# A change to a kernel

A Trainium2 kernel in raw Bass. Each change is traced through the code before it is run; then its result is given, and at the end why.

## The inputs

From the reference program:

~~~python
kernel_name = 'mk_adaln_d2_jaxref_r8_f4f94f'
~~~

The reference program's inputs, by name, type and shape:

~~~text
L0_attn_hidden_states: float32 [8, 512, 128]
L0_attn_Wq: float32 [128, 1024]
L0_attn_Wk: float32 [128, 256]
L0_attn_Wv: float32 [128, 256]
L0_attn_Wo: float32 [1024, 128]
L0_ffn_gate_w: float32 [8, 128]
L0_ffn_w1: float32 [8, 128, 512]
L0_ffn_w2: float32 [8, 512, 128]
L0_c: float32 [8, 128]
L0_wmod: float32 [128, 768]
L1_attn_w_q: float32 [128, 128]
L1_attn_w_k: float32 [128, 128]
L1_attn_w_v: float32 [128, 128]
L1_attn_w_o: float32 [128, 128]
L1_attn_rel_emb: float32 [65, 8]
L1_ffn_W1: float32 [8, 128, 512]
L1_ffn_b1: float32 [8, 512]
L1_ffn_W2: float32 [8, 512, 128]
L1_ffn_b2: float32 [8, 128]
L1_ffn_Wr: float32 [128, 8]
L1_ffn_br: float32 [8]
L1_c: float32 [8, 128]
L1_wmod: float32 [128, 768]
~~~

## The kernel

This version passes the check below. Parts that the changes do not touch are left out, as marked.

~~~python
from contextlib import ExitStack
import concourse.bass as bass
import numpy as np
from concourse import mybir
F32 = mybir.dt.float32
BF16 = mybir.dt.bfloat16
ALU = mybir.AluOpType
ACT = mybir.ActivationFunctionType
AX = mybir.AxisListType
P = 128
B, S, D = 8, 512, 128
NT = S // P
BANK = 512
H0, KV0, HD0 = 16, 4, 64
PAIRS = H0 // 2
H1, HD1 = 16, 8
RMAX = 32
CH = 16
NCH = P // CH
GRP = 4
# ... lines 21 to 23 left out
HALF = 4
# ... lines 25 to 27 left out
BAND_W = BAND_E0 + P
NU = H0 // GRP * NT
AUX, CTX = 6, 7
BACKS = 4
# ... lines 32 to 38 stand in the diff
        self.engine, self.seen = engine, {}
    def wait_ge(self, sem, value):
        if value > self.seen.get(sem.name, 0):
            self.engine.wait_ge(sem, value)
            self.seen[sem.name] = value
# ... lines 44 to 46 left out
    def mark(self, ins):
        self.n += 1
        ins.then_inc(self.sem, 1)
    def wait(self):
        self.waits.wait_ge(self.sem, self.n)
class Step:
    def __init__(self, kind, **of):
        self.kind = kind
        self.of = of
        self.aux = self.pool = self.n = None
# ... lines 57 to 59 left out
    def __init__(self, aux=0, pool=0):
        self.steps, self.aux, self.pool, self.count = [], aux, pool, {}
    def add(self, kind, aux=0, pool=0, **of):
        s = Step(kind, **of)
        s.aux, s.n = self.aux, self.count.get(kind, 0)
        self.aux += aux
        self.pool += pool
        s.pool = self.pool
        self.count[kind] = s.n + 1
        self.steps.append(s)
        return s
# ... lines 71 to 80 left out
def shape_constants():
# ... lines 82 to 84 left out
    out = {
        "rope0": np.stack([np.tile(c0, (P // HD0, 1)), np.tile(s0, (P // HD0, 1))], 1),
        "rope1": np.stack([np.tile(c1, (P // HD1, 1)), np.tile(s1, (P // HD1, 1))], 1),
        "ident": np.eye(P, dtype=np.float32),
        "causal": np.where(p[:, None] <= p[None, :], 0.0, NEG).astype(np.float32),
        "chunk_mask": (p[None, :] % CH == p[:, None] // HD1).astype(np.float32),
# ... lines 91 to 105 stand in the diff
    return out
def band_index():
    i = np.arange(CH)[:, None]
    e = np.arange(BAND_W)[None, :] - BAND_E0
    return np.clip(e - i, -RMAX, 0) + RMAX
def build(nc, t, out):
    ctx = ExitStack()
    with ctx:
        def sb(name, shape, dt=F32):
            return ctx.enter_context(nc.sbuf_tensor(name, shape, dt))
        def semaphore(name):
            return ctx.enter_context(nc.semaphore(name))
        psum = ctx.enter_context(nc.psum_tensor("psum", [P, 8, BANK], F32))
# ... lines 119 to 123 left out
        ident = sb("ident", [P, P])
        ident_bf = sb("ident_bf", [P, P], BF16)
        neg_ident = sb("neg_ident", [P, P], BF16)
        ones_bf = sb("ones_bf", [P, P], BF16)
        causal = sb("causal", [P, P], BF16)
# ... lines 129 to 134 left out
        colmax = sb("colmax", [P, 2, BANK])
# ... lines 136 to 138 left out
        rope_a = sb("rope_a", [P, 2, S])
        rope_b = sb("rope_b", [P, 2, S])
        raw = sb("raw", [P, 2, S])
        ctx_sum = sb("ctx_sum", [P, 2, 2, BANK])
# ... lines 143 to 154 left out
        def carve(shape, restart=False):
            if restart:
                Arena.at = 0
            n = int(np.prod(shape))
            a = arena[:, Arena.at:Arena.at + n]
            Arena.at += n
            assert Arena.at <= ARENA, Arena.at
            names = "abcd"[:len(shape)]
            if len(shape) == 1:
                return a
            return a.rearrange(f"p ({' '.join(names)}) -> p {' '.join(names)}",
                               **{k: v for k, v in zip(names, shape)})
# ... lines 167 to 169 left out
        ctxT = carve([PAIRS, S])
# ... lines 171 to 197 left out
        parts = [a[:, :, :].rearrange("p a s -> p (a s)").bitcast(BF16)[:, 0:3 * S].rearrange("p (c s) -> p c s", c=3)
                 for a in (rope_b, raw)]
# ... lines 200 to 206 stand in the diff
        band_T = carve([NCH + 2, P])
# ... lines 208 to 215 stand in the diff
        ctx1T = carve([S])
        gm = [carve([BANK]), rope_b[:, 1, :]]
# ... lines 218 to 225 stand in the diff
        small = raw[:, 1, :]
        wr, br_row, keep = small[:, 0:E], small[:, E:2 * E], small[:, 2 * E:2 * E + NT * E]
# ... lines 228 to 234 left out
        b1 = carve([E, FC])
        b2 = carve([D])
# ... lines 237 to 261 stand in the diff
        order = Order(pool=4)
        add = order.add
        st_of, centered, normed_h, tokened = {}, {}, {}, {}
        projected, rotated, value_of, out_of, routed, late_of = {}, {}, {}, {}, {}, {}
        cm_at, cm_counts = {}, {"v": 0, "a": 0}
# ... lines 267 to 273 stand in the diff
                L, what, b, i, z = (p[k] for k in ("L", "what", "b", "i", "z"))
                n_pool = (4 if what == "key" else 5) if L else (2 if what == "key" else 1)
# ... lines 276 to 324 left out
        def attention(L, order_of_units, side, end):
            first_unit = len(units)
            st = []
            for b in range(B):
                for g, i, k0 in order_of_units:
                    u = {"L": L, "b": b, "g": g, "i": i, "k0": k0, "n": len(units), "m": len(st)}
# ... lines 331 to 342 stand in the diff
            def maxima(u):
                u["maxima"] = add("maxima", aux=1, u=u)
            def values(u):
                n_aux = 0
                if L and u["m"] % 2:
# ... lines 348 to 354 stand in the diff
                finish_rotations()
            scores(st[0])
# ... lines 357 to 385 left out
        def spread_steps(side, steps, first, last):
            for k, f in enumerate(steps):
                side.setdefault(first + k * (last - first + 1) // len(steps), []).append(f)
# ... lines 389 to 391 left out
        first, rest0 = prepare0(0)
# ... lines 393 to 395 left out
        side = {-1: first + [all_x, lambda: add("constant_parts", pool=3)]}
# ... lines 397 to 452 left out
        def prepare1(b):
            def make(what):
                project(1, what, b, 0)
            return [lambda: tokens(1, "a", b), lambda: stat(1, "a", b), lambda: center(1, "a", b),
                    lambda: norm(1, "a", b), lambda: make("key"), lambda: make("query")]
# ... lines 458 to 461 left out
        for b in range(B):
# ... lines 463 to 466 left out
                add("back", b=b, x=x)
            for f in ahead[b:b + 1]:
# ... lines 469 to 492 stand in the diff
        barrier()
        def before2(b):
# ... lines 495 to 497 left out
        side = {}
# ... lines 499 to 520 left out
        UNITS = B * NU
        constants_of = [s for s in order.steps if s.kind == "constant_parts"]
# ... lines 523 to 533 stand in the diff
        mod_exp, silu_ready, mod_full, mod_ready, consts_ready = (
            semaphore(n) for n in ("mod_exp", "silu_ready", "mod_full", "mod_ready", "consts_ready"))
        aux_full, aux_drained, pool_done, dve_chain = (
            semaphore(n) for n in ("aux_full", "aux_drained", "pool_done", "dve_chain"))
        x_full, x_loaded, moments_ready, normed, rot_a, swapped, key_rest = (
            semaphore(n) for n in ("x_full", "x_loaded", "moments_ready", "normed", "rot_a", "swapped", "key_rest"))
        scored, colmax_dve, colmax_act, diag_ready, shifted, prob_ready, ctx_full, ctx_drained, recip, folded = (
            semaphore(n) for n in ("scored", "colmax_dve", "colmax_act", "diag_ready", "shifted", "prob_ready",
                                   "ctx_full", "ctx_drained", "recip", "folded"))
        colmax_ready = {"v": colmax_dve, "a": colmax_act}
        r_shift, r_exp, router_done, e_shift, e_exp, rw_ready = (
            semaphore(n) for n in ("r_shift", "r_exp", "router_done", "e_shift", "e_exp", "rw_ready"))
        split_cast, parts_cast, onehot_ready, gathered, xin_done, gate_full, gate_done = (
            semaphore(n) for n in ("split_cast", "parts_cast", "onehot_ready", "gathered", "xin_done", "gate_full",
                                   "gate_done"))
# ... lines 549 to 558 stand in the diff
        def stack_value(b):
            return 16 * 6 * (b // 2 + 1)
        def drained(s):
            return s.aux + 1
# ... lines 563 to 573 left out
        with nc.Block() as block:
            @block.sync
            def _(sp):
# ... lines 577 to 597 left out
                sp.dma_start(gate, t["gateT"]).then_inc(d_wo, 16)
                for s in order.steps:
                    if s.kind == "barrier":
                        meet_all(sp, s)
                        if s.n == 0:
                            sp.dma_start(iota, t["iota"]).then_inc(d_iota, 16)
                            sp.dma_start(iota_col, t["iota_col"]).then_inc(d_iota, 16)
                            sp.dma_start(w1, t["L0_w1"].rearrange("e d f -> d e f")).then_inc(d_ff0, 16)
# ... lines 606 to 612 stand in the diff
                            sp.dma_start(w1, t["L1_W1"].rearrange("e d f -> d e f")).then_inc(d_ff1, 16)
                            sp.dma_start(w2, t["L1_W2"].rearrange("e (c p) d -> p e c d", p=P)).then_inc(d_ff1, 16)
                            sp.dma_start(wr, t["Wr"]).then_inc(d_router, 16)
                            sp.dma_start(keep, t["keep"]).then_inc(d_router, 16)
                            sp.dma_start(br_row, t["br"].rearrange("(a e) -> a e", a=1).partition_broadcast(P)).then_inc(
                                d_router, 16)
                        else:
                            sp.dma_start(b1, t["b1"]).then_inc(d_w2, 16)
                            sp.dma_start(b2[0:E, :], t["b2"]).then_inc(d_w2, 16)
                    elif s.kind == "rotated" and s["L"]:
# ... lines 623 to 628 stand in the diff
                            w.wait_ge(y_done, 2 * E)
                        else:
                            w.wait_ge(scored, UNITS + (b - 1) * NU)
                        for r, pp in enumerate(parts_of):
                            row = 64 * (b % 2) + HD1 * r
# ... lines 634 to 639 stand in the diff
                        sp.dma_start(out_v[:, b * NT:(b + 1) * NT, :], out_tok[:, b % 2, :, :]).then_inc(d_out[b], 16)
                for b in range(B):
                    sp.wait_ge(d_out[b], 16)
            @block.tensor
            def _(pe):
                w = Waits(pe)
                def mm(o, lhsT, rhs, start, stop=True):
                    return pe.matmul(o, lhsT, rhs, start=start, stop=stop, skip_group_check=True)
# ... lines 648 to 668 left out
                for s in order.steps:
# ... lines 670 to 711 left out
                    elif k == "scores":
                        u = s["u"]
                        L, b, g, i, k0, n = (u[x] for x in ("L", "b", "g", "i", "k0", "n"))
# ... lines 715 to 717 left out
                        if L == 0:
# ... lines 719 to 728 left out
                            mm(psum[:, k0 + i, :], ident_bf[:, :],
                               causal[:, :].unsqueeze(1).to_broadcast([P, GRP, P]), False).then_inc(scored, 1)
                        else:
# ... lines 732 to 757 stand in the diff
                        z = u["n"] % 2
# ... lines 759 to 781 left out
                    elif k == "values":
# ... lines 783 to 785 left out
                        w.wait_ge(prob_ready, n + 1)
# ... lines 787 to 808 stand in the diff
                    elif k == "out_proj":
                        b, i = s["b"], s["i"]
                        w.wait_ge(pool_done, late_of[0, b, 3, i].pool)
                        w.wait_ge(d_wo, WO)
# ... lines 813 to 821 left out
                    elif k == "sel_load":
                        half = s["half"]
                        rows = HALF * E
# ... lines 825 to 909 left out
                    elif k == "value1":
                        b = s["b"]
                        w.wait_ge(d_w1, W1)
                        w.wait_ge(aux_drained, max(s.aux, drained(normed_h[1, "a", b])))
                        for n in range(NT):
# ... lines 915 to 932 stand in the diff
                        w.wait_ge(d_router, 48)
                        w.wait_ge(aux_drained, max(s.aux, drained(normed_h[1, "f", b])))
# ... lines 935 to 990 left out
            def _(act):
# ... lines 992 to 994 left out
                for s in order.steps:
# ... lines 996 to 1034 left out
                    elif k == "exp":
                        u = s["u"]
                        k0, i, n = u["k0"], u["i"], u["n"]
# ... lines 1038 to 1041 left out
                    elif k == "values" and s["u"]["L"] == 0:
                        u = s["u"]
                        g, n = u["g"], u["n"]
                        zp = n % 2
                        rows = slice(64 * (g % 2), 64 * (g % 2) + 64)
                        w.wait_ge(ctx_full, n + 1)
                        if n >= 4 and not g % 2:
                            w.wait_ge(pool_done, late_of[0, by_n[n - 2]["b"], by_n[n - 2]["g"], by_n[n - 2]["i"]].pool)
                        act.copy(ctx_sum[rows, 0, zp, :], psum[0:64, CTX, :])
                        act.copy(ctx_sum[rows, 1, zp, :], psum[64:128, CTX, :]).then_inc(ctx_drained, 1)
# ... lines 1052 to 1064 stand in the diff
                        w.wait_ge(aux_full, s.aux + 1)
                        act.copy(gexp[:, :, :], psum[:, AUX, 0:NT * E].rearrange("p (n e) -> p n e", n=NT)).then_inc(
# ... lines 1067 to 1120 left out
            def _(dve):
# ... lines 1122 to 1153 left out
                for s in order.steps:
# ... lines 1155 to 1186 left out
                    elif k == "rotated":
                        z = s["z"]
                        w.wait_ge(pool_done, s["of"].pool)
                        if s["L"] == 0 and s["b"] == 0:
                            w.wait_ge(rot_a, s["of"].n + 1)
                        dve.stream_shuffle(raw[:, z, :], rope_b[:, z, :], SWAP).then_inc(swapped, 1)
                        if s["L"] and s["what"] == "key":
                            w.wait_ge(swapped, s.n + 1)
                            w.wait_ge(pool_done, s["prev"].pool)
                            dve.scalar_tensor_tensor(rest, rope_a[:, z, :], rel0_col[:, 0:1], raw[:, z, :],
                                                     ALU.add, ALU.add).then_inc(key_rest, 1)
# ... lines 1198 to 1210 stand in the diff
                            w.wait_ge(scored, n + 1)
                            dve.tensor_reduce(colmax[:, n % 2, :], psum[:, k0:k0 + i + 1, :].rearrange("p j c -> p c j"),
                                              AX.X, ALU.max).then_inc(colmax_dve, 1)
                    elif k == "maxima":
# ... lines 1215 to 1220 left out
                        w.wait_ge(aux_drained, drained(s))
                        if u["m"] >= 2:
                            w.wait_ge(shifted, n - 1)
                        dve.tensor_tensor(negmax[:, z, :, :], neg_ident[:, :].unsqueeze(1).to_broadcast([P, GRP, P]),
                                          rowmax[:, z, :].unsqueeze(2).to_broadcast([P, GRP, P]),
# ... lines 1226 to 1237 stand in the diff
                        cols = slice(b * S + i * P, b * S + (i + 1) * P)
                        w.wait_ge(aux_full, s.aux + 1)
                        dve.scalar_tensor_tensor(xT[:, cols], psum[:, AUX, 0:P], mod[:, 0, GA_A, b:b + 1], xT[:, cols],
                                                 ALU.mult, ALU.add).then_inc(aux_drained, 1)
                    elif k == "router0":
                        b = s["b"]
                        w.wait_ge(aux_drained, drained(s))
# ... lines 1245 to 1323 left out
                    elif k == "down0":
# ... lines 1325 to 1328 left out
                        dve.tensor_tensor(xin[:, x, 4 * hb:4 * hb + 4, :],
                                          psum[:, 4 + r % 2, :].rearrange("p (s d) -> p s d", s=4),
                                          slot_gate[:, 4 * hb:4 * hb + 4, x].unsqueeze(2).to_broadcast([P, 4, D]),
# ... lines 1332 to 1338 stand in the diff
                        w.wait_ge(band_full, 1)
                        for kb, n in ((0, 4), (1, 4), (2, NCH + 2 - 8)):
                            dve.tensor_copy(band_T[:, 4 * kb:4 * kb + n, :],
                                            psum[:, kb, 0:n * P].rearrange("p (c q) -> p c q", c=n)).then_inc(band_done, 1)
# ... lines 1343 to 1349 left out
                    elif k == "back" and s["x"] == E - 1:
                        b = s["b"]
                        cols = slice(b * S, (b + 1) * S)
# ... lines 1353 to 1381 stand in the diff
                                              chunk_mask[:, 0:CH].unsqueeze(1).to_broadcast([P, BANK // CH, CH]),
                                              ALU.mult).then_inc(aux_drained, 1)
                    elif k == "finish1":
# ... lines 1385 to 1387 left out
                        dve.scalar_tensor_tensor(xT[:, cols], psum[:, AUX, :], mod[:, 1, GA_A, b:b + 1], xT[:, cols],
                                                 ALU.mult, ALU.add).then_inc(aux_drained, 1)
# ... lines 1390 to 1451 left out
            def _(pool):
# ... lines 1453 to 1463 left out
                for s in order.steps:
# ... lines 1465 to 1488 left out
                    elif k == "rotated":
                        L, what, b, i, z = (s[x] for x in ("L", "what", "b", "i", "z"))
                        w.wait_ge(swapped, s.n + 1)
                        if L == 0:
# ... lines 1493 to 1503 left out
                            else:
                                chain.wait()
                                chain.mark(pool.tensor_tensor(qT[b % 2][:, i, :], rope_a[:, z, :], raw[:, z, :], ALU.add))
                        else:
# ... lines 1508 to 1521 stand in the diff
                            chain.mark(pool.tensor_tensor(part[:, which, 2, :], rest, part[:, which, 1, :], ALU.subtract))
# ... lines 1523 to 1543 stand in the diff
                        chain.wait()
                        w.wait_ge(split_cast, 2 * half + 1)
# ... lines 1546 to 1551 left out
                    elif k == "before_gather":
# ... lines 1553 to 1559 left out
                        w.wait_ge(parts_cast, 2 * b + 2)
# ... lines 1561 to 1571 stand in the diff
    from concourse.bass_utils import run_bass_kernel_spmd
    a = {k: np.ascontiguousarray(v) for k, v in inputs.items()}
# ... lines 1574 to 1595 left out
~~~

## The check

Each version is built for the chip and then run in the instruction-level simulator with its race detector on. The run must end, and the outputs must be finite and agree with the reference within bounds. A version can fail by a data race, a semaphore race, a deadlock, NaN or inf, wrong values, a read of memory that it has not written, or a refusal by the build. The simulator fills memory that was never written with NaN and refuses most reads of bytes that still belong to an earlier tile. The race detector takes semaphore waits and drains, with what follows from them, as order. Queue order serves between TensorE's matmuls and transposes, except in the row-tile case below; on another engine it does not order a compute instruction's write after an earlier compute instruction's read, whatever the distance. It also counts as data races, when nothing orders them, two engines on one PSUM bank and 32-partition quadrant, reads included; two matmuls from different row tiles of one tiling mode into one bank and quadrant; and two Pool instructions in which different Q7 cores both read or both write the same 16 partitions, the cores being counted from each operand's start partition. A wait on an engine's compute instruction covers its earlier compute instructions. Most reads of SBUF or PSUM bytes last written under another tensor's name are refused, padding included.

## Change 1, to the kernel above

~~~diff
--- before.py
+++ after.py
@@ -32,7 +32,8 @@
 PARTS_K, PARTS_Q = (0, 0, 1, 1, 0, 2), (0, 1, 0, 1, 2, 0)
 ROWS = HD1 * len(PARTS_K)
 SH_A, SC_A, GA_A, SH_B, SC_B, GA_B = range(6)
-TABLES1 = 8 * P + 2 * S + 4 * D + BAND_W + (NCH + 2) * P + P + 1 + HD1 + P // 2
+QUAD = 32
+TABLES1 = QUAD + 2 * S + 4 * D + BAND_W + (NCH + 2) * P + P + 1 + HD1
 ARENA = 27360
 class Waits:
     def __init__(self, engine):
@@ -91,15 +92,9 @@
         "iota": np.tile(np.arange(P, dtype=np.float32), (P, 1)),
         "iota_col": p[:, None].astype(np.float32),
     }
-    fold = np.zeros((P, 8, P), np.float32)
-    for h in range(8):
-        for i in range(CH):
-            for d in range(HD1):
-                fold[i * HD1 + d, h, h * HD1 + d] = 1.0
+    fold = np.zeros((P, QUAD), np.float32)
+    fold[p, p % HD1] = 1.0
     out["fold"] = fold
-    r = p % 64
-    out["spread"] = (np.isin(r // HD1, (0, 1, 4))[:, None] &
-                     (r[:, None] % HD1 == p[None, :] % HD1)).astype(np.float32)
     keep = np.ones((P, NT * E), np.float32)
     keep[:, 0::E] = 0.0
     out["keep"] = keep
@@ -200,7 +195,7 @@
         tables_at = ARENA - TABLES1
         assert Arena.at <= tables_at
         Arena.at = tables_at
-        fold = carve([8, P])
+        fold = carve([QUAD])
         rope1 = carve([2, S])
         wq1, wk1, wv1, wo1 = (carve([D]) for _ in range(4))
         band = carve([BAND_W])
@@ -208,8 +203,6 @@
         chunk_mask = carve([P])
         rel0_col = carve([1])
         rel0_row = carve([HD1])
-        spread = carve([P // 2]).bitcast(BF16)
-        spread_f = colmax[:, 0, 0:P]
         scratch = [arena[:, select_at:select_at + 5 * S + 9], prob[:, :, :].rearrange("p a b -> p (a b)")]
         k_st = carve([H1 * S // 2], restart=True).bitcast(BF16).rearrange("p (h s) -> p h s", h=H1)
         q_st = carve([H1 * S // 2]).bitcast(BF16).rearrange("p (h s) -> p h s", h=H1)
@@ -218,8 +211,13 @@
         Arena.at = back_at
         qx = [carve([GRP, S])]
         part = carve([2, 3, S // 2]).bitcast(BF16)
-        v_head = carve([NT, H1, P])
+        v_head = carve([2, NT * H1, QUAD])
+        qraw = carve([2, GRP, S])
         qx.append(carve([GRP, S]))
+        qf = carve([S])
+        ctx_recip = carve([NT * GRP])
+        ctx_grp = ctx_sum[:, 0, 0, :]
+        ctx_tok = ctx_sum[:, 1, 0, :].rearrange("p (n h d) -> p n h d", n=NT, h=H1)
         assert Arena.at <= tables_at
         rest = ctx_sum[:, 0, 1, :]
         xn1 = ctx_sum[:, 1, 1, :].rearrange("p (n d) -> p n d", n=NT)
@@ -237,25 +235,28 @@
         rwT = carve([2, S])
         out_tok = carve([2, NT, D])
         parts_dram = nc.dram_tensor("qk_parts", (B, 2, P, 3, S), BF16, kind="Internal").ap()
+        q_dram = nc.dram_tensor("q_rotated", (B, P, S), F32, kind="Internal").ap()
         out_v = out.rearrange("b (n p) d -> p (b n) d", p=P)
         x_tok = t["x"].rearrange("b (n p) d -> p (b n) d", p=P)
         def tokens_of(L, which, b):
             tok = xn1 if L else xn[:, b * NT:(b + 1) * NT, :]
             z = b % 2 if L else which == "f"
             return (tok, SC_A, SH_A, z) if which == "a" else (tok, SC_B, SH_B, z)
-        def head_cols(n, first):
-            a = v_head[:, n, 0, first:first + HD1]
-            return bass.AP(a.tensor, a.offset, [list(a.ap[0]), [8 * P, 2], [P + HD1, 8], [1, HD1]])
+        def q_repeated(b, h):
+            a = q_dram[b, HD1 * h:HD1 * (h + 1), :]
+            return bass.AP(a.tensor, a.offset, [[0, CH], [S, HD1], [1, S]])
         def cols4(a, c):
             return a.rearrange("p (h q) -> p h q", h=GRP)[:, :, c * CH:(c + 1) * CH]
         def pair_probs(i, c):
             a = prob[:, 0, i * BANK + c * CH:i * BANK + (c + 1) * CH]
             return bass.AP(a.tensor, a.offset, [list(a.ap[0]), [4 * BANK + 2 * BANK, 2], [P, GRP], [1, CH]])
-        def band_keys(c):
-            if c >= NCH:
-                return slice(P - RMAX, P)
-            first, last = max(CH * c - RMAX, 0), CH * (c + 1)
-            return slice(first // 64 * 64, -(-last // 32) * 32)
+        def band_round(r, i):
+            chunks = [(q, 2 * q + r, 0) for q in range(3)]
+            if r < 2:
+                chunks.append((3, 6 + r, 0))
+            elif i:
+                chunks.append((3, r - 2, 1))
+            return chunks
         def band_slice(c):
             e0 = BAND_E0 - CH * c if c < NCH else BAND_E0 - P - CH * (c - NCH)
             return band[:, e0:e0 + P]
@@ -267,7 +268,7 @@
         units = []
         turned = {"n": 0, "pending": [], "last": [None, None]}
         sel_at, split_at, parts_at, h1_made, value1_of, expanded, finished = {}, {}, {}, {}, {}, {}, {}
-        gm_of = {}
+        gm_of, turn_of, back1_of, qmask_of = {}, {}, {}, {}
         def finish_rotations():
             while turned["pending"]:
                 p = turned["pending"].pop(0)
@@ -331,12 +332,7 @@
                     units.append(u)
                     st.append(u)
             def scores(u):
-                if L and u["m"] + NT < B * NU:
-                    a = u["m"] + NT
-                    add("scores", aux=1, u=u, expand=(a // NU, a % NU))
-                    expanded[a // NU, a % NU] = order.steps[-1]
-                else:
-                    add("scores", u=u, expand=None)
+                add("scores", u=u)
                 by = "v" if u["i"] else "a"
                 cm_counts[by] += 1
                 cm_at[u["n"]] = (by, cm_counts[by])
@@ -348,7 +344,9 @@
                     n_aux = 2
                 u["values"] = add("values", aux=n_aux, u=u)
             def late(u):
-                if (L and u["g"] % 2 and u["i"] == order_of_units[-1][1] and u["g"] // 2) or (not L and u["g"] % 2):
+                if L and u["i"] == order_of_units[-1][1]:
+                    turn_of[u["b"], u["g"]] = add("turn", aux=1, u=u)
+                if not L and u["g"] % 2:
                     late_of[L, u["b"], u["g"], u["i"]] = add("late", pool=1, u=u)
             for f in side.get(-1, []):
                 f()
@@ -469,24 +467,36 @@
                 f()
                 finish_rotations()
         barrier()
-        add("v_constants", pool=1 + NT)
+        add("v_constants", pool=1)
         def value1(b):
             value1_of[b] = add("value1", aux=1, b=b)
-        def expand(b, h):
-            expanded[b, h] = add("expand", aux=1, b=b, h=h)
+        def qload(a):
+            add("qload", a=a)
+        def qmask(a):
+            qmask_of[a] = add("qmask", pool=GRP, a=a)
+        def back1(b):
+            back1_of[b] = add("back1", aux=1, b=b)
         def finish1(b):
             finished[b] = add("finish1", aux=1, b=b)
         def route2(b):
             return [lambda: tokens(1, "f", b), lambda: stat(1, "f", b), lambda: center(1, "f", b),
                     lambda: norm(1, "f", b), lambda: add("router1", aux=1, b=b), lambda: add("weights1", b=b)]
-        side = {-1: [lambda: value1(0)] + [lambda h=h: expand(0, h) for h in range(GRP)],
-                B * NU: [lambda: finish1(B - 1)]}
+        NG = H1 // GRP
+        side = {-1: [lambda: qload(0), lambda: qload(1), lambda: value1(0), lambda: qmask(0), lambda: qload(2),
+                     lambda: qmask(1), lambda: qload(3)],
+                B * NU: [lambda: back1(B - 1), lambda: finish1(B - 1)]}
         for b in range(B):
             if b:
-                side.setdefault(b * NU, []).append(lambda b=b: value1(b))
+                side.setdefault(b * NU + 1, []).append(lambda b=b: back1(b - 1))
                 side.setdefault(b * NU + 3, []).append(lambda b=b: finish1(b - 1))
             if b + 1 < B:
-                spread_steps(side, prepare1(b + 1), b * NU, b * NU + 5)
+                spread_steps(side, prepare1(b + 1) + [lambda b=b: value1(b + 1)], b * NU, b * NU + 6)
+        for a in range(2, B * NG):
+            n = NT * (a - 2) + 2
+            side.setdefault(n, []).append(lambda a=a: qmask(a))
+        for a in range(NG, B * NG):
+            n = max(NT * (a - 4) + 2, (a // NG - 1) * NU + 8)
+            side.setdefault(n, []).append(lambda a=a: qload(a))
         spread_steps(side, route2(0), (B - 1) * NU + 4, (B - 1) * NU + 11)
         order1 = [(g, i, k0) for g in range(H1 // GRP) for i, k0 in ((1, 4), (3, 0), (0, 4), (2, 0))]
         attention(1, order1, side, lambda: None)
@@ -523,11 +533,13 @@
         v_constants = [s for s in order.steps if s.kind == "v_constants"][0]
         late_n = {s["u"]["n"]: s.n for s in order.steps if s.kind == "late"}
         POOL_KINDS = ("constant_parts", "stat", "project", "rotated", "late", "split_prob", "before_gather",
-                      "v_constants")
+                      "v_constants", "qmask")
         d_const, d_x0, d_x, d_w0, d_wo, d_ff0, d_w1, d_ff1, d_iota, d_w2, d_router = (
             semaphore(n) for n in ("d_const", "d_x0", "d_x", "d_w0", "d_wo", "d_ff0", "d_w1", "d_ff1", "d_iota",
                                    "d_w2", "d_router"))
         d_parts = {w: semaphore(f"d_parts_{w}") for w in ("key", "query")}
+        d_qf = semaphore("d_qf")
+        d_qraw = [semaphore(f"d_qraw{z}") for z in range(2)]
         d_stack = [{w: semaphore(f"d_stack_{w}{z}") for w in ("key", "query")} for z in range(2)]
         d_out = [semaphore(f"d_out{b}") for b in range(B)]
         meet = semaphore("meet")
@@ -549,10 +561,10 @@
         up_full, hid_done, down_full, y_done, slots_full, back_ready, backed, x1_ready = (
             semaphore(n) for n in ("up_full", "hid_done", "down_full", "y_done", "slots_full", "back_ready", "backed",
                                    "x1_ready"))
-        band_ready, band_full, band_done, v_zero, out_full, out_copied, slots_chosen = (
-            semaphore(n) for n in ("band_ready", "band_full", "band_done", "v_zero", "out_full", "out_copied",
+        band_ready, band_full, band_done, out_full, out_copied, slots_chosen = (
+            semaphore(n) for n in ("band_ready", "band_full", "band_done", "out_full", "out_copied",
                                    "slots_chosen"))
-        CONST, W0, XREST, WO, W1 = 16 * 5, 16 * 5, 16 * 2, 16 * 9, 16 * 10
+        CONST, W0, XREST, WO, W1 = 16 * 5, 16 * 5, 16 * 2, 16 * 9, 16 * 9
         def meet_all(eng, s):
             eng.drain().then_inc(meet, 1)
             eng.wait_ge(meet, 5 * (s.n + 1))
@@ -606,7 +618,7 @@
                             sp.dma_start(w2, t["L0_w2"].rearrange("e (c p) d -> p e c d", p=P)).then_inc(d_ff0, 16)
                             for dst, src in ((wq1, "w_qT"), (wk1, "w_kT"), (wv1, "w_vT"), (wo1, "w_oT"),
                                              (fold, "fold"), (rope1, "rope1"), (band, "band"),
-                                             (chunk_mask, "chunk_mask"), (spread_f, "spread")):
+                                             (chunk_mask, "chunk_mask")):
                                 sp.dma_start(dst, t[src]).then_inc(d_w1, 16)
                             sp.dma_start(rel0_row, t["rel_emb"][0:1, :].partition_broadcast(P)).then_inc(d_w1, 16)
                         elif s.n == 1:
@@ -623,6 +635,8 @@
                         b, what = s["b"], s["what"]
                         which, parts_of, stack = ((0, PARTS_K, k_st) if what == "key" else (1, PARTS_Q, q_st))
                         w.wait_ge(pool_done, s.pool)
+                        if what == "query":
+                            sp.dma_start(q_dram[b], qf).then_inc(d_qf, 16)
                         sp.dma_start(parts_dram[b, which], part[:, which, :, :]).then_inc(d_parts[what], 16)
                         w.wait_ge(d_parts[what], 16 * (b + 1))
                         if b < 2:
@@ -634,6 +648,14 @@
                             sp.dma_start(stack[row:row + HD1, :, :],
                                          parts_dram[b, which, :, pp, :].rearrange("(h d) s -> d h s", h=H1)).then_inc(
                                              d_stack[b % 2][what], 16)
+                    elif s.kind == "qload":
+                        a = s["a"]
+                        b, g = divmod(a, NG)
+                        if a >= 2:
+                            w.wait_ge(pool_done, qmask_of[a - 2].pool)
+                        w.wait_ge(d_qf, 16 * (b + 1))
+                        for h in range(GRP):
+                            sp.dma_start(qraw[:, a % 2, h, :], q_repeated(b, GRP * g + h)).then_inc(d_qraw[a % 2], 16)
                     elif s.kind == "store":
                         b = s["b"]
                         w.wait_ge(out_copied, b + 1)
@@ -732,26 +754,20 @@
                             r0 = 64 * (b % 2)
                             w.wait_ge(d_stack[b % 2]["key"], stack_value(b))
                             w.wait_ge(d_stack[b % 2]["query"], stack_value(b))
+                            mm(psum[:, k0 + i, :], ident_bf[:, :],
+                               causal[:, :].unsqueeze(1).to_broadcast([P, GRP, P]), True)
                             for j in range(i + 1):
                                 for h in range(GRP):
                                     mm(psum[:, k0 + j, h * P:(h + 1) * P],
                                        k_st[r0:r0 + ROWS, GRP * g + h, j * P:(j + 1) * P],
-                                       q_st[r0:r0 + ROWS, GRP * g + h, i * P:(i + 1) * P], start=(h == 0))
-                            mm(psum[:, k0 + i, :], ident_bf[:, :],
-                               causal[:, :].unsqueeze(1).to_broadcast([P, GRP, P]), False)
-                            if s["expand"]:
-                                eb, eh = s["expand"]
-                                e0 = 64 * (eb % 2)
-                                w.wait_ge(d_stack[eb % 2]["query"], stack_value(eb))
-                                w.wait_ge(aux_drained, s.aux)
-                                mm(psum[:, AUX, :], spread[e0:e0 + ROWS, :], q_st[e0:e0 + ROWS, eh, :],
-                                   True).then_inc(aux_full, 1)
-                            w.wait_ge(aux_drained, max(drained(expanded[b, GRP * g + h]) for h in range(GRP)))
-                            for c in list(range(NCH)) + ([NCH, NCH + 1] if i else []):
-                                kb, cc = (k0 + i, c) if c < NCH else (k0 + i - 1, c - NCH)
-                                keys = band_keys(c)
-                                ins = mm(cols4(psum[keys, kb, :], cc), band_slice(c)[:, keys],
-                                         qx[z][:, :, i * P + cc * CH:i * P + (cc + 1) * CH], False)
+                                       q_st[r0:r0 + ROWS, GRP * g + h, i * P:(i + 1) * P], start=(h == 0 and j < i))
+                            w.wait_ge(pool_done, qmask_of[NG * b + g].pool)
+                            for r in range(4):
+                                for q, c, before in band_round(r, i):
+                                    keys = slice(QUAD * q, QUAD * (q + 1))
+                                    ins = mm(cols4(psum[keys, k0 + i - before, :], c),
+                                             band_slice(NCH * before + c)[:, keys],
+                                             qx[z][:, :, i * P + c * CH:i * P + (c + 1) * CH], False)
                             ins.then_inc(scored, 1)
                     elif k == "maxima":
                         u = s["u"]
@@ -787,22 +803,23 @@
                         w.wait_ge(band_done, 3)
                         if pair:
                             band_values(u, 0)
-                        first = g % 2 == 0 and i == order1[0][1]
+                        first = i == order1[0][1]
                         w.wait_ge(aux_drained, drained(value1_of[b]))
-                        w.wait_ge(ctx_drained, UNITS + 2 * b + g // 2)
+                        w.wait_ge(ctx_drained, UNITS + NG * b + g)
                         for j in range(i + 1):
                             for h in range(GRP):
-                                ins = mm(psum[:, CTX, i * P:(i + 1) * P], v_head[:, j, GRP * g + h, :],
+                                ins = mm(psum[QUAD * h:QUAD * (h + 1), CTX, i * P:(i + 1) * P],
+                                         v_head[:, b % 2, H1 * j + GRP * g + h, :],
                                          prob[:, n % 2, j * BANK + h * P:j * BANK + (h + 1) * P],
-                                         start=(first and j == 0 and h == 0))
+                                         start=(first and j == 0))
                         if pair:
                             band_values(u, 1)
                             for half in range(2):
                                 w.wait_ge(aux_drained, s.aux + half + 1)
                                 for h in range(GRP):
-                                    ins = mm(psum[:, CTX, :].rearrange("p (w r c j) -> p w r c j", w=2, r=2, j=CH)[
+                                    ins = mm(psum[QUAD * h:QUAD * (h + 1), CTX, :].rearrange("p (w r c j) -> p w r c j", w=2, r=2, j=CH)[
                                                  :, :, i - 2, 4 * half:4 * half + 4, :],
-                                             fold[:, GRP * (g % 2) + h, :],
+                                             fold,
                                              gm[half].rearrange("p (c w h j) -> p w c h j", c=4, w=2, h=GRP)[
                                                  :, :, :, h, :], False)
                                 ins.then_inc(folded, 1)
@@ -915,18 +932,22 @@
                             ins = mm(psum[:, AUX, n * P:(n + 1) * P], hT[:, b % 2, n * P:(n + 1) * P], wv1,
                                      start=(n == 0))
                         ins.then_inc(aux_full, 1)
-                    elif k == "expand":
-                        b, h = s["b"], s["h"]
-                        r0 = 64 * (b % 2)
-                        w.wait_ge(d_stack[b % 2]["query"], stack_value(b))
-                        w.wait_ge(band_ready, 1)
+                    elif k == "turn":
+                        b, g = s["u"]["b"], s["u"]["g"]
+                        w.wait_ge(ctx_drained, UNITS + NG * b + g + 1)
                         w.wait_ge(aux_drained, s.aux)
-                        mm(psum[:, AUX, :], spread[r0:r0 + ROWS, :], q_st[r0:r0 + ROWS, h, :],
-                           True).then_inc(aux_full, 1)
+                        for n in range(NT):
+                            ins = pe.transpose(psum[:, AUX, n * P:(n + 1) * P], ctx_grp[:, n * P:(n + 1) * P],
+                                               ident[:, :])
+                        ins.then_inc(aux_full, 1)
+                    elif k == "back1":
+                        w.wait_ge(aux_drained, max(s.aux, drained(turn_of[s["b"], NG - 1])))
+                        for n in range(NT):
+                            ins = pe.transpose(psum[:, AUX, n * P:(n + 1) * P],
+                                               ctx_tok[:, n, :, :].rearrange("p h d -> p (h d)"), ident[:, :])
+                        ins.then_inc(aux_full, 1)
                     elif k == "finish1":
-                        b = s["b"]
-                        w.wait_ge(pool_done, late_of[1, b, 3, order1[-1][1]].pool)
-                        w.wait_ge(aux_drained, s.aux)
+                        w.wait_ge(aux_drained, max(s.aux, drained(back1_of[s["b"]])))
                         mm(psum[:, AUX, :], wo1, ctx1T, True).then_inc(aux_full, 1)
                     elif k == "router1":
                         b = s["b"]
@@ -1052,13 +1073,14 @@
                     elif k == "values":
                         u = s["u"]
                         b, g = u["b"], u["g"]
-                        if g % 2 == 1 and u["i"] == order1[-1][1]:
-                            rows = slice(64 * (g // 2), 64 * (g // 2) + 64)
+                        if u["i"] == order1[-1][1]:
                             w.wait_ge(folded, u["m"] + 1)
-                            if b:
-                                w.wait_ge(pool_done, late_of[1, b - 1, 3, order1[-1][1]].pool)
-                            act.copy(ctx_sum[rows, 0, 0, :], psum[0:64, CTX, :])
-                            act.copy(ctx_sum[rows, 1, 0, :], psum[64:128, CTX, :]).then_inc(ctx_drained, 1)
+                            if u["m"] >= NT:
+                                w.wait_ge(aux_full, turn_of[divmod(NG * b + g - 1, NG)].aux + 1)
+                            act.copy(ctx_grp, psum[:, CTX, :]).then_inc(ctx_drained, 1)
+                    elif k == "back1":
+                        w.wait_ge(aux_full, s.aux + 1)
+                        act.copy(ctx1T, psum[:, AUX, :]).then_inc(aux_drained, 1)
                     elif k == "router0":
                         b = s["b"]
                         w.wait_ge(router_done, b)
@@ -1198,13 +1220,6 @@
                     elif k == "scores":
                         u = s["u"]
                         i, k0, n = u["i"], u["k0"], u["n"]
-                        if s.of["expand"]:
-                            eb, eh = s["expand"]
-                            w.wait_ge(aux_full, s.aux + 1)
-                            dve.tensor_tensor(qx[(eh // GRP) % 2][:, eh % GRP, :].rearrange("p (i q) -> p i q", i=NT),
-                                              psum[:, AUX, :].rearrange("p (i q) -> p i q", i=NT),
-                                              chunk_mask.unsqueeze(1).to_broadcast([P, NT, P]),
-                                              ALU.mult).then_inc(aux_drained, 1)
                         if i:
                             if u["m"] >= 2:
                                 w.wait_ge(aux_full, by_n[n - 2]["maxima"].aux + 1)
@@ -1226,12 +1241,8 @@
                                           ALU.mult).then_inc(diag_ready, 1)
                     elif k == "late":
                         u = s["u"]
-                        if u["L"]:
-                            zp = 0
-                            w.wait_ge(ctx_drained, UNITS + 2 * u["b"] + u["g"] // 2 + 1)
-                        else:
-                            zp = u["n"] % 2
-                            w.wait_ge(ctx_drained, u["n"] + 1)
+                        zp = u["n"] % 2
+                        w.wait_ge(ctx_drained, u["n"] + 1)
                         dve.reciprocal(ctx_sum[:, 1, zp, :], ctx_sum[:, 1, zp, :]).then_inc(recip, 1)
                     elif k == "out_proj":
                         b, i = s["b"], s["i"]
@@ -1332,7 +1343,6 @@
                                           ALU.mult).then_inc(y_done, 1)
                     elif k == "band":
                         w.wait_ge(d_w1, W1)
-                        dve.tensor_copy(spread, spread_f)
                         chain.mark(dve.tensor_copy(rel0_col, band[:, 0:1]))
                         chain.wait()
                         dve.tensor_scalar(band, band, rel0_col[:, 0:1], None, ALU.subtract).then_inc(band_ready, 1)
@@ -1353,29 +1363,27 @@
                         w.wait_ge(backed, E * (b + 1))
                         dve.scalar_tensor_tensor(xT[:, cols], psum[:, 4 + b % 2, :], mod[:, 0, GA_B, b:b + 1], xT[:, cols],
                                                  ALU.mult, ALU.add).then_inc(x1_ready, 1)
-                    elif k == "v_constants":
-                        dve.memset(v_head[:, 0:NT // 2, :, :].rearrange("p a b c -> p (a b c)"), 0.0).then_inc(v_zero, 1)
                     elif k == "value1":
                         w.wait_ge(pool_done, v_constants.pool)
                         w.wait_ge(aux_full, s.aux + 1)
-                        for n in range(NT):
-                            ins = dve.tensor_tensor(head_cols(n, 0),
-                                                    psum[:, AUX, n * P:(n + 1) * P].rearrange("p (a h d) -> p a h d",
-                                                                                              a=2, h=8),
-                                                    rel0_row.unsqueeze(1).unsqueeze(1).to_broadcast([P, 2, 8, HD1]),
-                                                    ALU.add)
-                        ins.then_inc(aux_drained, 1)
-                    elif k == "expand":
-                        h = s["h"]
+                        dve.tensor_tensor(v_head[:, s["b"] % 2, :, 0:HD1],
+                                          psum[:, AUX, :].rearrange("p (a d) -> p a d", d=HD1),
+                                          rel0_row.unsqueeze(1).to_broadcast([P, NT * H1, HD1]),
+                                          ALU.add).then_inc(aux_drained, 1)
+                    elif k == "turn":
+                        g = s["u"]["g"]
+                        turned_ctx = psum[:, AUX, :].rearrange("p (a c) -> p a c", c=QUAD)
                         w.wait_ge(aux_full, s.aux + 1)
-                        dve.tensor_tensor(qx[(h // GRP) % 2][:, h % GRP, :].rearrange("p (i q) -> p i q", i=NT),
-                                          psum[:, AUX, :].rearrange("p (i q) -> p i q", i=NT),
-                                          chunk_mask.unsqueeze(1).to_broadcast([P, NT, P]), ALU.mult).then_inc(
-                                              aux_drained, 1)
+                        chain.mark(dve.reciprocal(ctx_recip.unsqueeze(2), turned_ctx[:, :, HD1:HD1 + 1]))
+                        chain.wait()
+                        dve.tensor_tensor(ctx_tok[:, :, GRP * g:GRP * (g + 1), :],
+                                          psum[:, AUX, :].rearrange("p (n h c) -> p n h c", n=NT, h=GRP)[:, :, :, 0:HD1],
+                                          ctx_recip.rearrange("p (n h) -> p n h", n=NT).unsqueeze(3).to_broadcast(
+                                              [P, NT, GRP, HD1]), ALU.mult).then_inc(aux_drained, 1)
                     elif k == "values" and s["u"]["L"] and s["u"]["m"] % 2:
                         m = s["u"]["m"]
                         for half in range(2):
-                            w.wait_ge(folded, m - 2 + half + 1)
+                            w.wait_ge(folded, m - 2 + half)
                             w.wait_ge(aux_full, s.aux + half + 1)
                             dve.tensor_tensor(gm[half].rearrange("p (a j) -> p a j", j=CH),
                                               psum[:, AUX, :].rearrange("p (a j) -> p a j", j=CH),
@@ -1508,14 +1516,17 @@
                             which = 0 if what == "key" else 1
                             if what == "key":
                                 w.wait_ge(key_rest, b + 1)
+                                whole = rest
                             else:
+                                whole = qf
+                                w.wait_ge(d_qf, 16 * b)
                                 chain.wait()
-                                chain.mark(pool.tensor_tensor(rest, rope_a[:, z, :], raw[:, z, :], ALU.add))
+                                chain.mark(pool.tensor_tensor(qf, rope_a[:, z, :], raw[:, z, :], ALU.add))
                             w.wait_ge(d_parts[what], 16 * b)
                             chain.wait()
-                            chain.mark(pool.tensor_copy(part[:, which, 0, :], rest))
-                            chain.wait()
-                            chain.mark(pool.tensor_tensor(rest, rest, part[:, which, 0, :], ALU.subtract))
+                            chain.mark(pool.tensor_copy(part[:, which, 0, :], whole))
+                            chain.wait()
+                            chain.mark(pool.tensor_tensor(rest, whole, part[:, which, 0, :], ALU.subtract))
                             chain.wait()
                             chain.mark(pool.tensor_copy(part[:, which, 1, :], rest))
                             chain.wait()
@@ -1523,21 +1534,25 @@
                     elif k == "late":
                         u = s["u"]
                         L, b, g, i = (u[x] for x in ("L", "b", "g", "i"))
-                        zp = 0 if L else u["n"] % 2
+                        zp = u["n"] % 2
                         w.wait_ge(recip, late_n[u["n"]] + 1)
-                        if L:
-                            if b:
-                                w.wait_ge(aux_full, finished[b - 1].aux + 1)
-                            chain.wait()
-                            chain.mark(pool.tensor_tensor(ctx1T, ctx_sum[:, 0, 0, :], ctx_sum[:, 1, 0, :], ALU.mult))
-                        else:
-                            if b:
-                                w.wait_ge(aux_full, out_of[b - 1, i].aux + 1)
-                            chain.wait()
-                            chain.mark(pool.tensor_tensor(ctxT[:, 2 * g - 2:2 * g + 2, i * P:(i + 1) * P],
-                                                          ctx_sum[:, 0, zp, :].rearrange("p (a q) -> p a q", a=4),
-                                                          ctx_sum[:, 1, zp, :].rearrange("p (a q) -> p a q", a=4),
-                                                          ALU.mult))
+                        if b:
+                            w.wait_ge(aux_full, out_of[b - 1, i].aux + 1)
+                        chain.wait()
+                        chain.mark(pool.tensor_tensor(ctxT[:, 2 * g - 2:2 * g + 2, i * P:(i + 1) * P],
+                                                      ctx_sum[:, 0, zp, :].rearrange("p (a q) -> p a q", a=4),
+                                                      ctx_sum[:, 1, zp, :].rearrange("p (a q) -> p a q", a=4),
+                                                      ALU.mult))
+                    elif k == "qmask":
+                        a = s["a"]
+                        w.wait_ge(d_qraw[a % 2], 16 * GRP * (a // 2 + 1))
+                        if a >= 2:
+                            w.wait_ge(scored, UNITS + NT * (a - 1))
+                        for h in range(GRP):
+                            chain.wait()
+                            chain.mark(pool.tensor_tensor(qx[a % 2][:, h, :].rearrange("p (i q) -> p i q", i=NT),
+                                                          qraw[:, a % 2, h, :].rearrange("p (i q) -> p i q", i=NT),
+                                                          chunk_mask.unsqueeze(1).to_broadcast([P, NT, P]), ALU.mult))
                     elif k == "split_prob":
                         half = s["half"]
                         bs = slice(half * HALF, (half + 1) * HALF)
@@ -1561,11 +1576,7 @@
                         chain.mark(pool.tensor_tensor(parts[z][:, 2, :], tok, parts[z][:, 1, :], ALU.subtract))
                     elif k == "v_constants":
                         chain.wait()
-                        chain.mark(pool.memset(v_head[:, NT // 2:NT, :, :].rearrange("p a b c -> p (a b c)"), 0.0))
-                        w.wait_ge(v_zero, 1)
-                        for n in range(NT):
-                            chain.wait()
-                            chain.mark(pool.memset(head_cols(n, 64), 1.0))
+                        chain.mark(pool.memset(v_head[:, :, :, :].rearrange("p a b c -> p (a b c)"), 1.0))
                     assert chain.n == s.pool or k not in POOL_KINDS, (k, chain.n, s.pool)
 def kernel(**inputs):
     import concourse.bacc as bacc
~~~

### Trace

1. The hunks in order.
- Constants: `QUAD = 32`; `TABLES1` loses 8·P−32 and P//2. `fold` becomes [128, 32], and "spread" goes.
- Arena: `fold`, `v_head` [2,64,32], `qraw` [2,4,512], `qf`, `ctx_recip` [16]; views `ctx_grp`, `ctx_tok` of `ctx_sum`. New DRAM `q_dram`, helpers `q_repeated` and `band_round`.
- Order: scores lose the expand; layer 1 late becomes `turn`; new `qload`, `qmask`, `back1`; `value1` moves one batch ahead; `v_constants` counts 1.
- Semaphores: `d_qf`, two `d_qraw`; `v_zero` goes; `W1` = 16·9.
- SP: one load fewer, the `q_dram` store, `qload`.
- PE: causal first, band by quadrants, CTX by quadrants, `turn`, `back1`, `finish1` waits.
- ACT: CTX copy per group, `back1` copy. DVE: expand removed, `value1`, `turn`, `folded` wait. Pool: `qf`, `qmask`, memset 1.0.

2. Space. `qx[0]` 2048, `part` 1536, `v_head` 4096 + `qraw` 4096 (the old `v_head` was 8192), `qx[1]` 2048, `qf` 512, `ctx_recip` 16. Growth is 528 words; `tables_at` rises by 992 + 64 = 1056. The final assert has more slack than before. The table carves add to 32+2S+4D+BAND_W+10P+P+1+8, exactly `TABLES1`.

3. Does `qf` meet live layer 0 bytes? Batch 0's query rotation runs before the barrier. `qf` starts 13824 words above `back_at`, where the old layout ended, below or inside the 1056 words freed from the tables. The layer 0 carves and `back_at` are left out, so the overlap cannot be decided here. `qraw` and `v_head` are first written after the barrier.

4. Loads: wq1, wk1, wv1, wo1, fold, rope1, band, chunk_mask are eight, plus `rel0_row`: 9·16 = `W1`. DVE waits for it in `band`. Pool's read of `chunk_mask` and PE's of `band` in the scores come after the barrier, so the removed PE `band_ready` wait leaves no hole if the band step precedes the barrier; PE's own `value1` waits `d_w1` for `fold`.

5. `qf`. Pool waits `d_qf >= 16*b` before rewriting it; SP issues the store after `pool_done >= s.pool`. Marks are qf, copy, subtract, copy, subtract: 5, equal to `n_pool`. `rest` receives the difference before its next read.

6. `qload`. The source `[[0,16],[S,8],[1,S]]` puts q[8h+d] at partition 8i+d, and `chunk_mask` is q%16 == p//8, which is what expand produced. Both sides hold 65536 elements, though one view is 3-D and the other [128,512]; the Trainium skill does not say a DMA needs equal ranks. A source may repeat. The leading dims 16 and 128 allow 16 engines.

7. `d_qraw`. a=0: four DMAs, 64; Pool waits 64·(0+1). a=2: SP first waits `qmask_of[0].pool`, which lies after Pool saw 64, so counts never mix; Pool waits 128. a=31: 64·16 = 1024 on slot 1, after 16 loads. Rewriting `qraw` waits for the masks that read it.

8. `qmask` against PE. a=2 waits `scored >= UNITS+4`, units 0–3, the readers of `qx[0]`. a=31 waits UNITS+120, units up to 119, group 29. PE waits `qmask_of[NG*b+g].pool`. Right both ways.

9. Can that wait close a cycle? `qmask(2)` stands at side 2 and needs unit 3, which needs only `qmask(0)`. `qmask(4)` is at 10; `qload(4)` at 8, after the query projection at 5. `qload(6)` and `qmask(4)` share side 10; the qmask loop is added first, so `qmask(4)` precedes. At side 6 a rotation may follow `qmask(3)`, but DVE's rotation waits on the project at 5, ahead of it. At side 118 `center` follows `qmask`, and is no Pool kind. No cycle appears.

10. Scores start flags. Causal with start=True covers bank k0+i whole; j=i then adds (`h == 0 and j < i` false). For j<i, h=0 clears the bank's bits and h=1..3 overwrite disjoint columns. For i=0 only the causal start remains. Correct.

11. Band coverage. Chunk c needs keys 16c−31 to 16c+15. Quadrant 0 needs c=0..3, quadrant 1 c=2..5, quadrant 2 c=4..7, quadrant 3 c=6,7, plus previous-block c=0,1. `2*q+r` for r=0..3, `6+r`, and `r-2` with before=1 give exactly these. Other past keys have a zero difference; future ones are causal. Output starts 0/32/64/96 with 32 columns are legal, and K=128 makes these column tiles, not different row tiles.

12. CTX. Each head writes its own quadrant: rows 0–7 value, 8–31 the probability sum from memset 1.0. start is set for each h at j=0 of i=1; units 3, 0, 2 overwrite clear columns and then add. `fold` fills rows 0–7 and adds zero elsewhere. Blocks 1,3 then 0,2 are written before their folds. `ctx_drained` is UNITS+4b+g before the first write; ACT adds one per group: it agrees.

13. The `folded` wait. The pair ending at odd m raises it to m and m+1. `gm[half]` was last read by the fold at m−2+half, exactly the new wait. At m=1 it is −1 or 0, with no earlier reader in this layer. Closed.

14. `turn`. ACT copies after `folded >= m+1`, and from m ≥ 4 after the previous turn's `aux_full`, so PE has finished reading `ctx_grp`. PE waits for the copy. Column 32(4n+h)+8 is the sum, so `ctx_recip` index 4n+h fits. The reciprocal is chained before its use. The next reciprocal waits `aux_full`, behind PE's `aux_drained` wait, which covers the old read.

15. `back1`. Side 16b+1 must follow the last turn of batch b−1; the main loop is left out, but the waits name that turn. All 16 heads are written by four turns. Turn (b,0) follows unit 16b+3, so DVE's `aux_full` wait covers `back1`'s read of `ctx_tok`. ACT writes `ctx1T` after `aux_full`, behind `finish1(b-1)` in PE order; `finish1` waits `drained(back1)`.

16. `value1`. Its psum order (n,h,d) matches index 16j+head. `value1(b+1)` is the seventh step over 7 units, at 16b+6, after PE's last reads of slot (b+1)%2 for batch b−1; `aux_full` covers them. The values wait `drained(value1_of[b])`. Only the first 8 columns are overwritten, so the ones survive.

17. Pool counts: `qmask` 4 marks, `v_constants` 1, layer 1 late none, in step with the assert.

18. No fault is established. The riskiest new access is the reload of `qraw`, closed by `w.wait_ge(pool_done, qmask_of[a - 2].pool)`. Residual risk lies in the unseen loop order around `back1`, the pre-barrier bytes under `qf`, and the DMA's unequal ranks. The forecast is a pass.

Verdict before the run: it passes the check (chance of passing: 77 in 100).

### Result

The version passed the check. It also gave the right result on a Trainium2 chip.

## Why change 1 passed

A near version deadlocked:

~~~text
DeadlockException: Deadlock detected!
simulate(): machine quiescent with 9 timeline(s) still parked — deadlock:
  Core 0: SP waits for an instruction of its own.
  Core 0: SP is stuck at I-137 (DMACopy, kernel.py:657): d_qf (Sem113) is 16 and must be >= 32. SP I-151 (DMACopy, kernel.py:638) would add 16, but comes 11 instructions after this wait, on the same engine; 6 more instructions would add to it.
  Core 0: PE is stuck at I-5877 (EventSemaphore, just before kernel.py:668): d_stack_key1 (Sem118) is 0 and must be >= 96. SP I-144 (DMACopy, kernel.py:647) would add 16, but comes 5 instructions after I-137, where SP is stuck; 23 more instructions would add to it.
[cut]
~~~

From that version to this one:

~~~diff
--- before.py
+++ after.py
@@ -495,6 +495,7 @@
             n = NT * (a - 2) + 2
             side.setdefault(n, []).append(lambda a=a: qmask(a))
-            if a + 2 < B * NG:
-                side[n].append(lambda a=a: qload(a + 2))
+        for a in range(NG, B * NG):
+            n = max(NT * (a - 4) + 2, (a // NG - 1) * NU + 8)
+            side.setdefault(n, []).append(lambda a=a: qload(a))
         spread_steps(side, route2(0), (B - 1) * NU + 4, (B - 1) * NU + 11)
         order1 = [(g, i, k0) for g in range(H1 // GRP) for i, k0 in ((1, 4), (3, 0), (0, 4), (2, 0))]
~~~

It holds because each `qload` of a later batch is traced after the step that stores that batch's rotated queries. SP issues in program order. `w.wait_ge(d_qf, 16 * (b + 1))` can therefore only be met if `sp.dma_start(q_dram[b], qf).then_inc(d_qf, 16)` stands earlier on SP.

`n = max(NT * (a - 4) + 2, (a // NG - 1) * NU + 8)` ensures this. For a=4, batch 1, it gives max(2, 8) = 8. `spread_steps` puts the query projection at position 5. For a=8 it gives 24, against a projection at 21. `qmask(4)`, at 10, still follows its load.

The near version traced `qload(a + 2)` directly after `qmask(a)`, so `qload(4)` fell at position 2. Its message fits: SP is stuck with `d_qf` at 16 where 32 is needed, and I-151, which would add 16, comes 11 instructions later on SP. The six further adders match batches 2 to 7. PE then lacks `d_stack_key1`, because I-144 is also behind I-137.

The deciding rule, that a wait cannot be met by an increment behind it on the same engine, comes from the message. The near version on a chip: not run.

The trace in hindsight. Step 9 decided it: "`qload(4)` at 8, after the query projection at 5". It argues from the projection and never names SP's own `q_dram` store, whose place in SP order is the real condition. That this store follows within the next steps rests on left-out lines. Step 18 ranks the `qraw` reload riskiest, while the near version broke on the `d_qf` wait beside it.

Step 3 (bytes under `qf`) and step 15 (place of `back1`) rested on left-out lines. The simulator pass settles both for this build, and also the unequal ranks of step 6; the correct chip result agrees with it.

To carry over. When a change adds a DMA to an in-order queue that waits on a semaphore raised by another DMA of the same queue, work out both trace positions for the first item of each later batch, and check that the raising DMA comes first.
